# A change to a kernel

A Trainium2 kernel in raw Bass. Each change is traced through the code before it is run; then its result is given, and at the end why.

## The inputs

From the reference program:

~~~python
kernel_name = 'mk_macaron_d1_jaxref_r8_d968ab'
_drawn_inputs = setup_inputs
def setup_inputs(seed: int=0):
    np.random.seed(seed)
    _w = jnp.asarray
    def _L0_attn_setup():
        import jax, jax.numpy as jnp
        import numpy as np
        D_MODEL = 128
        N_HEADS = 4
        N_KV_HEADS = 2
        HEAD_DIM = D_MODEL // N_HEADS
        N_REP = N_HEADS // N_KV_HEADS
        EPS_RMS = 1e-06
        EPS_NORM = 1e-12
        def _rmsnorm(x, w):
            var = jnp.mean(jnp.square(x), axis=-1, keepdims=True)
            return x * jax.lax.rsqrt(var + EPS_RMS) * w
        def _l2norm(x):
            n = jnp.sqrt(jnp.sum(jnp.square(x), axis=-1, keepdims=True))
            return x / jnp.maximum(n, EPS_NORM)
        key = jax.random.key(seed)
        ks = jax.random.split(key, 8)
        B, L = (2, 512)
        s = 0.02
        return {'x': jax.random.normal(ks[0], (B, L, D_MODEL), dtype=jnp.float32), 'norm_w': jnp.ones((D_MODEL,), dtype=jnp.float32), 'Wq': jax.random.normal(ks[1], (D_MODEL, N_HEADS * HEAD_DIM), dtype=jnp.float32) * s, 'Wk': jax.random.normal(ks[2], (D_MODEL, N_KV_HEADS * HEAD_DIM), dtype=jnp.float32) * s, 'Wv': jax.random.normal(ks[3], (D_MODEL, N_KV_HEADS * HEAD_DIM), dtype=jnp.float32) * s, 'Wo': jax.random.normal(ks[4], (N_HEADS * HEAD_DIM, D_MODEL), dtype=jnp.float32) * s, 'gate': jnp.asarray(0.1, dtype=jnp.float32), 'log_temperature': jnp.asarray(np.log(10.0), dtype=jnp.float32)}
    _L0_attn_in = _L0_attn_setup()
    def _L0_ffn_setup():
        import jax, jax.numpy as jnp
        import numpy as np
        DIM = 128
        HIDDEN = 384
        SCALE = 1.0 / 127.0
        def _dequant(w_int, dtype):
            return w_int.astype(dtype) * jnp.asarray(SCALE, dtype)
        key = jax.random.key(seed)
        k_x, k_g, k_u, k_d = jax.random.split(key, 4)
        x = jax.random.normal(k_x, (4, 256, DIM), dtype=jnp.float32)
        w_gate = jax.random.randint(k_g, (HIDDEN, DIM), -127, 128, dtype=jnp.int32)
        w_up = jax.random.randint(k_u, (HIDDEN, DIM), -127, 128, dtype=jnp.int32)
        w_down = jax.random.randint(k_d, (DIM, HIDDEN), -127, 128, dtype=jnp.int32)
        return {'x': x, 'w_gate': w_gate, 'w_up': w_up, 'w_down': w_down}
    _L0_ffn_in = _L0_ffn_setup()
    _d = {'L0_attn_x': _L0_attn_in['x'], 'L0_attn_norm_w': _L0_attn_in['norm_w'], 'L0_attn_Wq': _L0_attn_in['Wq'], 'L0_attn_Wk': _L0_attn_in['Wk'], 'L0_attn_Wv': _L0_attn_in['Wv'], 'L0_attn_Wo': _L0_attn_in['Wo'], 'L0_attn_gate': _L0_attn_in['gate'], 'L0_attn_log_temperature': _L0_attn_in['log_temperature'], 'L0_ffn_w_gate': _L0_ffn_in['w_gate'], 'L0_ffn_w_up': _L0_ffn_in['w_up'], 'L0_ffn_w_down': _L0_ffn_in['w_down']}
    _x0 = _d['L0_attn_x']
    _d['L0_attn_x'] = jax.random.normal(jax.random.fold_in(jax.random.key(seed), 1), (8, 1024, 128), dtype=_x0.dtype)
    del _x0
    return _d
def setup_inputs(seed=0):
    import zlib
    import numpy as np
    out = dict(_drawn_inputs(seed))
    spreads = {'L0_attn_norm_w': (1.0, 0.6)}
    factors = {'L0_attn_Wq': 64.0, 'L0_attn_Wk': 64.0, 'L0_attn_Wv': 64.0, 'L0_attn_Wo': 64.0}
    for name, (base, spread) in spreads.items():
        noise = np.random.default_rng([zlib.crc32(name.encode()), seed]).standard_normal(out[name].shape)
        drawn = base * np.exp(spread * noise) if base else spread * noise
        out[name] = jnp.asarray(drawn.astype(out[name].dtype))
    for name, factor in factors.items():
        out[name] = (out[name] * factor).astype(out[name].dtype)
    return out
~~~

## The kernel

This version passes the check below. Parts that the changes do not touch are left out, as marked.

~~~python
import concourse.bass as bass
from concourse import mybir
from contextlib import ExitStack
dt = mybir.dt
ALU = mybir.AluOpType
ACT = mybir.ActivationFunctionType
AXX = mybir.AxisListType.X
def macaron_kernel(nc, x, norm_w, wq, wk, wv, wo, gate, log_temp, w_gate, w_up, w_down, out):
    f32, f16, bf16, i32 = dt.float32, dt.float16, dt.bfloat16, dt.int32
    P = 128
    B, L, D = x.shape
    HID = w_gate.shape[0]
    NJ = HID // P
# ... lines 14 to 17 left out
    TPC = 4
    CH = TPC * P
    NT = B * L // P
    NC = NT // TPC
# ... lines 22 to 28 left out
    ot = out.rearrange("b l d -> (b l) d").rearrange("(t p) d -> p t d", p=P)
    ctx = ExitStack()
    with ctx:
        def sb(name, shape, d=f32):
            return ctx.enter_context(nc.sbuf_tensor(name, shape, d))
        def sem(name):
            return ctx.enter_context(nc.semaphore(name))
        X = sb("X", [P, NT, D])
# ... lines 37 to 63 left out
        k_ffn = sb("k_ffn", [P, 1])
        k_lim = sb("k_lim", [P, 1])
        k_exp = sb("k_exp", [P, 1])
        k_wo = sb("k_wo", [P, 1])
        gate_t = sb("gate_t", [P, 1])
        lt_t = sb("lt_t", [P, 1])
# ... lines 70 to 76 stand in the diff
        XS = [w_words[:, i * CH:(i + 1) * CH].bitcast(f16).rearrange("p (s t n) -> p s t n", s=2, t=TPC)
              for i in range(2)]
        NW = 1
        WD = sb("WD", [P, NW, P])
        SG = sb("SG", [P, NJ, CH])
        H = [sb(f"H{i}", [P, NJ, CH]) for i in range(2)]
        CUT = CH
        HH = [sb(f"HH{i}", [P, NJ * CH - CUT], f16) for i in range(2)]
        HL = [sb(f"HL{i}", [P, NJ * CH - CUT], f16) for i in range(2)]
# ... lines 86 to 107 left out
        PVS = sb("PVS", [P, 2, CH])
        RD = sb("RD", [P, CH])
# ... lines 110 to 112 left out
        ON = sb("ON", [P, CH])
        OH = sb("OH", [P, CH], f16)
        OL = sb("OL", [P, CH], f16)
        ps = ctx.enter_context(nc.psum_tensor("ps", [P, 8, CH], f32))
        bank = [ps[:, 2 * i:2 * i + 2, :] for i in range(4)]
        G, U = ps[:, 0:NJ, :], ps[:, NJ:2 * NJ, :]
        XP = bank[3][:, 0, :]
        DN = bank[3][:, 1, :].rearrange("p (t d) -> p t d", t=TPC)
        SCORES = bank[0:2]
        PVD = bank[2][:, :, :]
# ... lines 123 to 125 left out
        loads = [(0, 1), (1, 2)] + [(c, c + 2) for c in range(2, NC, 2)]
        s_xin = [sem(f"s_xin{i}") for i in range(len(loads))]
        s_w = [sem(f"s_w{i}") for i in range(3)]
        s_lt, s_gate_in = sem("s_lt"), sem("s_gate_in")
        s_low, s_wtl = sem("s_low"), sem("s_wtl")
        (s_cast, s_wo_in, s_one, s_wready, s_wprep, s_wt, s_wpe, s_kact, s_const, s_hot) = [sem("s_" + n) for n in (
            "cast", "wo_in", "one", "wready", "wprep", "wt", "wpe", "kact", "const", "hot")]
        (s_stat, s_rstd, s_xn, s_xh, s_xl, s_gate, s_up, s_silu, s_h, s_hh, s_hl, s_dn,
         s_res, s_out, s_wd) = [sem("s_" + n) for n in (
            "stat", "rstd", "xn", "xh", "xl", "gate", "up", "silu", "h", "hh", "hl", "dn",
            "res", "out", "wd")]
        (a_stat, a_rstd, a_coef, a_xn, a_y, a_xh, a_xl, a_sq, a_ss, a_inv, a_qn, a_hi, a_h2, a_lo, a_full,
# ... lines 138 to 143 stand in the diff
        def w_part(r):
            lo, hi = w_parts[r]
            return w_bank[r].bitcast(f16).rearrange("p (j n) -> p j n", n=P)[:, 0:hi - lo, :]
        block = ctx.enter_context(nc.Block())
        def drive(eng, step, n, head, tail):
            for i in range(head):
                step(i, i)
            with eng.Fori(0, (n - head - tail) // 2) as it:
                for u in range(2):
                    step(head + u, it * 2 + (head + u))
            for i in range(n - tail, n):
# ... lines 155 to 161 stand in the diff
                    if 0 <= k + off < NC and (op, k + off) not in early:
                        op(k + off, c + off)
            def single(i):
                step(i, i)
                if i in after:
                    after[i]()
            if not loop:
                for i in range(-hi, NC - lo):
                    single(i)
                return
            for i in range(-hi, first):
                single(i)
            with eng.Fori(0, (last - first) // 2) as it:
                for u in range(2):
                    step(first + u, it * 2 + (first + u))
            for i in range(last, NC - lo):
                single(i)
        def tiles(c):
            return X[:, bass.ds(c * TPC, TPC), :] if not isinstance(c, int) else \
                X[:, c * TPC:(c + 1) * TPC, :]
        def tile(c, t):
            if isinstance(c, int):
                return X[:, c * TPC + t, :]
            return X[:, bass.ds(c * TPC + t, 1), :].rearrange("p t d -> p (t d)")
        def o_norm(e, m, first=False):
            e.wait_ge(a_pvc, 2 * m + 2)
            if not first:
                e.wait_ge(a_ol, m)
# ... lines 190 to 195 stand in the diff
            e.wait_ge(a_pvc, 2 * m + 2)
            e.wait_ge(a_ol, m)
# ... lines 198 to 205 stand in the diff
        def o_lo(e, m):
            e.wait_ge(a_oh, m + 1)
            e.tensor_tensor(OL[:, :], ON[:, :], OH[:, :], ALU.subtract).then_inc(a_ol, 1)
        def group(g):
            ph, c = divmod(g, NC)
            return (c if c < 2 else 1 + c // 2) if not ph else NC // 2 + 1 + c // 2
        def loaded(e, c):
            for i, (lo, hi) in enumerate(loads):
                if lo <= c < hi:
                    e.wait_ge(s_xin[i], 16)
        def hidden_16(k):
            return H[k % 2].rearrange("p j n -> p (j n)")[:, CUT:]
        def ffn_dve(e, ph, only=None, after={}, between={}):
            def stats(k, c):
                if ph == 0:
                    loaded(e, c)
                g = c + NC * ph
# ... lines 223 to 227 left out
            def aggregate(k, c):
                e.wait_ge(s_stat, 2 * (c + NC * ph) + 1)
                if ph:
                    e.wait_ge(s_rstd, 3 * group(NC))
# ... lines 232 to 234 left out
            def moments(k, c):
                stats(k, c)
                aggregate(k, c)
            def hidden(k, c):
                g = c + NC * ph
                e.wait_ge(s_silu, g + 1)
                e.wait_ge(s_up, g + 1)
                if k >= 2 or ph:
                    e.wait_ge(s_dn, g - 1)
# ... lines 244 to 257 stand in the diff
                        .then_inc(a_last, 1)
            if only is not None:
                ops = dict(stats=stats, aggregate=aggregate, moments=moments, hidden=hidden)
                for name, c in only:
                    ops[name](c, c)
                return
            early = [(op, c) for c in range(NE if ph else 2)
# ... lines 265 to 271 stand in the diff
                g = c + NC * ph
                r = 3 * group(g)
                var, mean = MV[:, c:c + n, :, 1], MV[:, c:c + n, :, 0]
                rs, nb = RS[:, c:c + n, :], NB[:, c:c + n, :]
                e.wait_ge(s_stat, 2 * (g + n))
                if ph:
                    e.wait_ge(s_xn, NC)
                e.tensor_tensor(nb, mean, minus[:, 0:n, :], ALU.mult)
                e.tensor_tensor(rs, var, eps_ln[:, 0:n, :], ALU.add).then_inc(s_rstd, 1)
# ... lines 281 to 283 left out
                e.tensor_tensor(nb, nb, rs, ALU.mult).then_inc(s_rstd, 1)
            def rstd_first(k, c):
                rstd(k, c, 1)
            def rstd_pair(k, c):
                if c % 2 == 0:
                    rstd(k, c)
            def x_hi(k, c):
                g = c + NC * ph
# ... lines 292 to 294 left out
            def x_lo(k, c):
                e.wait_ge(s_xh, c + NC * ph + 1)
# ... lines 297 to 311 stand in the diff
                    ops[name](c, c)
# ... lines 313 to 320 stand in the diff
                e.wait_ge(s_rstd, 3 * group(g) + 3)
                if k >= 2 or ph:
# ... lines 323 to 327 left out
            def x_hi(k, c):
                g = c + NC * ph
# ... lines 330 to 335 left out
            def silu(k, c):
                g = c + NC * ph
                e.wait_ge(s_gate, g + 1)
                if k >= 1 or ph:
# ... lines 340 to 350 stand in the diff
            if only is not None:
                ops = dict(normalise=normalise, x_hi=x_hi, silu=silu)
                for name, c in only:
                    ops[name](c, c)
# ... lines 355 to 365 stand in the diff
                    for a, (wp, xp) in enumerate(passes):
                        i = e.matmul(out[:, j, :], WT[:, wp, w * NJ + j, :], XT[k % 2][:, xp, :],
                                     start=a == 0, stop=a == len(passes) - 1)
                return i
            def gate_(k, c):
                g = c + NC * ph
# ... lines 372 to 374 left out
                if ph == 0 and k == 0:
                    e.wait_ge(s_wt, 1)
                    if low:
                        e.wait_ge(s_wtl, 2)
                if ph and k == 0:
                    e.wait_ge(a_exp, 2 * NG * B)
                products(k, 0, G).then_inc(s_gate, 1)
            def up(k, c):
                g = c + NC * ph
                if k >= 1 or ph:
                    e.wait_ge(s_h, g)
                if ph == 0 and k == 0:
                    e.wait_ge(s_wt, 2)
# ... lines 388 to 405 stand in the diff
                        e.wait_ge(s_hl, g + 1)
                    elif not wp:
# ... lines 408 to 430 stand in the diff
            return i_
        groups = [(qc, i) for qc in range(QCS) for i in range(TPC * (qc + 1))]
        NG = len(groups)
        G0 = TPC
        USES = {0: [("qkv", 0, 0), ("qkv", 0, 1)], 1: [("qkv", 1, 0), ("qkv", 1, 1)],
                3: [("wo", 1)], 8: [("rows", 0)], 10: [("wo", 0)], 11: [("rows", 1)]}
        MOVED = {0: [], 1: [], 3: USES[0], 4: USES[1]}
# ... lines 438 to 442 left out
        def bank_uses(shift):
            def planned(us):
                return [v for u in us
# ... lines 446 to 451 stand in the diff
                  [(k, u) for k in range(B) for g in range(NG) for u in uses_in(k, g)]
            reads = {a_cp: 0, a_free: 0}
            USE = {}
            for n, (k, u) in enumerate(seq):
                s = a_cp if u[0] == "qkv" else a_free
                reads[s] += 1
                USE[k, u] = (n, s, reads[s])
            in_batch = [u for g in range(NG) for u in uses_in(1, g)]
            PER = {a_cp: sum(u[0] == "qkv" for u in in_batch),
                   a_free: sum(u[0] != "qkv" for u in in_batch), a_full: len(in_batch)}
            def home(n):
                return XP if n < 4 else MB[n % 2]
            def at_batch(s, k, b, v):
                return v if k is None or isinstance(b, int) else v + (b - k) * PER[s]
            def await_full(e, k, b, u):
                n = USE[k, u][0]
                e.wait_ge(a_full, at_batch(a_full, k, b, n + 1))
                return home(n)
            def await_read(e, k, b, u):
                n, s, v = USE[k, u]
                e.wait_ge(s, at_batch(s, k, b, v))
            return uses_in, await_full, await_read, seq, USE, home
# ... lines 474 to 480 stand in the diff
                n = width(g)
                G = b * NG + g
                if k * NG + g >= 1:
                    e.wait_ge(a_exp, 2 * G + hp - 1)
                if hp == 0 and i == 0:
                    e.wait_ge((d_u if shift else d_t)[qc], b * 16 + 16)
                diag = i >= TPC * qc
                for h in range(2):
                    o = SCORES[hp][:, h, 0:n]
                    i_ = e.matmul(o, QKT[k % 2][:, i // TPC, NH + hp, i % TPC * P:(i % TPC + 1) * P],
                                  QKT[k % 2][:, qc, 2 * hp + h, CH - n:CH], start=True, stop=True)
                if diag:
                    for h in range(2):
                        i_ = e.matmul(SCORES[hp][:, h, 0:P], ident16[:, :], causal[:, :], start=False,
                                      stop=True, skip_group_check=True)
                i_.then_inc(a_s, 1)
            def weigh(k, b, g):
                qc, i = groups[g]
                n = width(g)
                G = b * NG + g
                e.wait_ge(a_exp, 2 * G + 2)
                again = i == 0 and k * QCS + qc >= 1
                if again:
                    e.wait_ge(a_pvc, 2 * (b * QCS + qc) - 1)
                done = i >= TPC * qc
                for h in range(NH):
                    v0 = DQ + DK + HD * (h // 2)
                    e.matmul(PVD[HD * h:HD * h + HD, 0, CH - n:CH], V[k % 2][:, i, v0:v0 + HD],
                             PT[g % 2][:, h, 0:n], start=i == 0, stop=done, skip_group_check=True)
                if again:
                    e.wait_ge(a_pvc, 2 * (b * QCS + qc))
# ... lines 512 to 515 left out
                i_.then_inc(a_pv, 1)
            def use(k, b, u):
                rb = 0 if k is None else b + 1 if u[0] != "wo" else b - u[1]
                n = USE[k, u][0]
                dst = home(n)
# ... lines 521 to 524 left out
                if n >= 4:
                    pk, pu = seq[n - 2]
                    if k is None or isinstance(b, int):
                        await_read(e, pk, pk, pu)
                    else:
                        await_read(e, pk, b + (pk - k), pu)
# ... lines 531 to 550 left out
                else:
                    e.wait_ge(a_ol, rb * 2 + u[1] + 1)
                    i_ = project(e, dst)
                i_.then_inc(a_full, 1)
            if first is not None:
                use(None, None, ("qkv",) + first)
                return
            early = [u for k, u in seq if k is None and u[0] != "qkv" and u[:2] != ("m", 1)]
            late = [u for k, u in seq if k is None and u[0] != "qkv" and u not in early]
            e.wait_ge(a_cp, 4)
            e.wait_ge(s_h, NC)
            if shift:
                e.wait_ge(s_res, NC)
                for u in early:
                    use(None, None, u)
            def keep_running(n):
                for _ in range(n):
                    e.matmul(XP, ident16[:, :], WT[:, 0, 0:4, :].rearrange("p j n -> p (j n)"), start=True,
                             stop=True)
            if not shift:
# ... lines 571 to 573 left out
            if not shift:
                keep_running(5)
            def step(k, b):
                for g in range(NG):
                    if g + 1 < NG:
                        scores(k, b, g + 1, 0)
                        scores(k, b, g + 1, 1)
# ... lines 581 to 586 stand in the diff
                            use(None, None, u)
                    if k == 0 and g == 3:
                        e.wait_ge(s_res, NC)
# ... lines 590 to 595 stand in the diff
            _, await_full, await_read, _, _, _ = bank_uses(shift)
            def exps(k, b, g):
                n = width(g)
                G = b * NG + g
                for hp in range(2):
                    e.wait_ge(a_s, 2 * G + hp + 1)
                    if hp == 0 and k * NG + g >= 2:
                        e.wait_ge(a_pv, G - 1)
                    e.activation(PT[g % 2][:, 2 * hp:2 * hp + 2, 0:n], SCORES[hp][:, :, 0:n], ACT.Exp,
                                 scale=k_exp[:, 0:1]).then_inc(a_exp, 1)
            def x_hi(m, half):
# ... lines 607 to 619 left out
            def squares(kk, m, k, b, half):
                await_read(e, k, b, ("qkv", half, 1))
# ... lines 622 to 626 left out
            def stack_hi(m, half):
                e.wait_ge(a_qn, m + 1)
                if not (isinstance(m, int) and m < 2):
                    e.wait_ge((d_u if shift else d_t)[half], (m - half) * 8)
                e.activation(ST[half][:, :, :, 0, :].rearrange("p h t d -> p t h d"),
                             QN[half][:, :, :, :], ACT.Copy).then_inc(a_hi, 1)
            def pv_out(m, G, first=False):
                e.wait_ge(a_pv, G)
                if not first:
                    e.wait_ge(a_on, m)
                for i in range(2):
                    e.activation(PVS[:, i, :], PVD[:, i, :], ACT.Copy).then_inc(a_pvc, 1)
            if first is not None:
                what, half, *c = first
                if what == "v_out":
                    v_out(0, half, None, None, half, *c)
                elif what == "squares":
                    squares(0, half, None, None, half)
                else:
                    stack_hi(half, half)
# ... lines 647 to 653 stand in the diff
                    if g == 0 and k >= 1:
                        pv_out(b * 2 - 1, b * NG)
                    if g == G0 and k >= 1:
                        pv_out(b * 2, b * NG + G0)
                    if g + 1 < NG:
                        exps(k, b, g + 1)
                    elif k + 1 < B:
                        exps(k + 1, b + 1, 0)
                    if g == 2 and k >= 1:
                        o_hi(e, b * 2 - 1)
                    if g == 8:
                        o_hi(e, b * 2)
                    if k == B - 1 and g in HEAD:
                        ffn_act(e, 1, [("normalise", HEAD[g])])
                    if k == 0 and g == G0 - 1:
                        pv_out(0, G0, True)
                    if k + 1 < B:
                        if k == 0 and g == 1:
                            x_hi(3, 1)
# ... lines 673 to 676 left out
                        if g_ in (5, 6):
                            stack_hi(m0 + (g_ == 6), int(g_ == 6))
                    if k + 2 < B and g in (9, 10):
# ... lines 680 to 686 stand in the diff
                rstds_b(m, q)
            def rstds_a(m, q):
                e.wait_ge(a_stat, 2 * m + 2)
                if not (isinstance(m, int) and m < 4):
                    e.wait_ge(a_y, m - 3)
                e.tensor_tensor(rv[q], AMV[q][:, :, 1], eps_ln[:, 0, :], ALU.add).then_inc(a_coef, 1)
                e.wait_ge(a_coef, 5 * m - 9)
                e.tensor_tensor(RMS[q], rv[q], eps_rms[:, :], ALU.mult).then_inc(a_coef, 1)
                e.wait_ge(a_coef, 5 * m - 8)
                e.tensor_tensor(RMS[q], RMS[q], AMV[q][:, :, 1], ALU.add)
                e.tensor_tensor(rv[q], rv[q], nhalf[:, 0, :], ALU.pow).then_inc(a_coef, 1)
            def rstds_b(m, q):
                e.wait_ge(a_coef, 5 * m - 7)
                e.tensor_tensor(RMS[q], RMS[q], nhalf[:, 0, :], ALU.pow).then_inc(a_rstd, 1)
                e.tensor_tensor(A1[q], rv[q], one[:, :], ALU.add).then_inc(a_coef, 1)
                e.tensor_tensor(B1[q], rv[q], AMV[q][:, :, 0], ALU.mult).then_inc(a_coef, 1)
# ... lines 703 to 705 left out
            def x_lo(m, half):
# ... lines 707 to 710 left out
                e.tensor_tensor(AS[half][:, 1, :, :], AN[half][:, :, :], AS[half][:, 0, :, :],
                                ALU.subtract).then_inc(a_xl, 1)
            def stack_lo(m, half):
# ... lines 714 to 717 left out
                e.tensor_tensor(ST[half][:, NH:NQK, :, 1, :], qn[:, NH:NQK, :, :],
                                ST[half][:, NH:NQK, :, 0, :], ALU.subtract).then_inc(a_lo, 1)
# ... lines 720 to 726 left out
            def step(k, b):
                m0 = 2 * (b + 1)
                nxt = k + 1 < B
# ... lines 730 to 750 left out
        def att_dve(e, shift, first=None):
            _, await_full, await_read, _, _, _ = bank_uses(shift)
            def stats(m, c, q):
                if isinstance(m, int) and m < 4:
                    e.wait_ge(s_res, m + 1)
# ... lines 756 to 767 left out
            def normalise(m, c, q, part=(0, TPC)):
# ... lines 769 to 788 left out
            def sums(m, half):
                e.wait_ge(a_sq, m + 1)
                e.tensor_reduce(SS[half][:, :, :], SQ[:, :, :].rearrange("p t (h d) -> p t h d", d=HD),
                                AXX, ALU.add).then_inc(a_ss, 1)
                e.wait_ge(a_ss, 2 * m + 1)
                e.tensor_scalar(SS[half][:, :, :], SS[half][:, :, :], 1.0 / (QSCALE * QSCALE), k_lim[:, 0:1],
                                ALU.mult, ALU.max).then_inc(a_ss, 1)
            def root(done, n, S2, Y, T, rounds=(0, 3)):
                if rounds[0] == 0:
                    e.tensor_scalar(Y.bitcast(i32), S2.bitcast(i32), -0.5, float(0x5f3759df), ALU.mult,
                                    ALU.add).then_inc(done, 1)
                for r in range(*rounds):
                    e.wait_ge(done, n + 3 * r + 1)
                    e.scalar_tensor_tensor(T, Y, -0.5, S2, ALU.mult, ALU.mult).then_inc(done, 1)
                    e.wait_ge(done, n + 3 * r + 2)
                    e.tensor_tensor(T, T, Y, ALU.mult).then_inc(done, 1)
                    e.wait_ge(done, n + 3 * r + 3)
                    e.scalar_tensor_tensor(Y, T, 1.5, Y, ALU.add, ALU.mult).then_inc(done, 1)
# ... lines 807 to 809 left out
            def first_factors(part):
# ... lines 811 to 813 left out
                if part == 0:
                    e.wait_ge(a_stat, 4)
                    e.wait_ge(s_wt, 3)
                    e.tensor_scalar(V1[:, 0, :, :], var, LN_EPS, None, ALU.add).then_inc(a_fac, 1)
# ... lines 818 to 828 left out
                e.tensor_tensor(B4[:, 0:2, :], Y[:, 0, :, :], mean, ALU.mult).then_inc(a_fac, 1)
# ... lines 830 to 845 left out
            def rows(m, k, b, half):
# ... lines 847 to 852 left out
                await_read(e, k, b, ("m", half, NH - 1, TPC - 1, half))
# ... lines 854 to 857 left out
                e.tensor_scalar(st[0], MN[:, :, :], -1.0, None, ALU.mult).then_inc(a_mx, 1)
# ... lines 859 to 861 left out
            def wo_out(k, b, u, c):
                src = await_full(e, k, b, u).rearrange("p (t d) -> p t d", t=TPC)
                e.scalar_tensor_tensor(tiles(c), src, k_wo[:, 0:1], tiles(c), ALU.mult, ALU.add)\
                    .then_inc(a_free, 1)
# ... lines 866 to 899 left out
            def step(k, b):
                m0 = (b + 1) * 2
                nxt = k + 1 < B
                later = k + 2 < B
                q = 2 * (k % 2)
                if later:
                    stats(m0 + 2, m0 + 2, q)
                if k >= 1:
                    o_norm(e, b * 2 - 1)
                if not nxt:
                    ffn_dve(e, 1, [("moments", c) for c in range(4)])
                if later:
                    stats(m0 + 3, m0 + 3, q + 1)
                if nxt:
# ... lines 914 to 916 left out
                if k >= 1:
                    wo_out(k, b, ("wo", 1), b * 2 - 1)
                if nxt:
# ... lines 920 to 923 left out
                if nxt:
# ... lines 925 to 928 left out
                if later:
                    normalise(m0 + 2, m0 + 2, q)
                    normalise(m0 + 3, m0 + 3, q + 1)
                if nxt:
# ... lines 933 to 945 stand in the diff
        def by_heat(e, att, hot, rest=lambda: None):
            with e.If(hot < 1):
                att(e, False)
                rest()
            with e.Else():
                att(e, True)
                rest()
        def turn_ffn(e, ph, c):
            g = c + NC * ph
# ... lines 955 to 967 left out
        def turn(e, shift):
# ... lines 969 to 972 left out
            def qk(m):
                e.wait_ge(a_lo, m + 1)
                e.wait_ge(a_h2, m + 1)
                if m // QCS >= 2:
                    e.wait_ge(a_exp, (m // QCS - 1) * 2 * NG)
# ... lines 978 to 981 left out
            for k in range(B):
                for half in range(2):
                    qk(2 * k + half)
                for half in range(2):
                    if k + 1 < B:
# ... lines 987 to 989 left out
        def _(e):
            e.dma_start(X[:, 0:TPC, :], xt[:, 0:TPC, :]).then_inc(s_xin[0], 16)
# ... lines 992 to 996 left out
            e.dma_start(X[:, TPC:2 * TPC, :], xt[:, TPC:2 * TPC, :]).then_inc(s_xin[1], 16)
            for c in range(NC):
                if 2 + c < len(loads):
                    lo, hi = loads[2 + c]
                    e.dma_start(X[:, lo * TPC:hi * TPC, :], xt[:, lo * TPC:hi * TPC, :])\
# ... lines 1002 to 1005 left out
            hot = is_hot(e)
            def store(c):
                e.wait_ge(s_res, NC + c + 1)
                e.dma_start(ot[:, c * TPC:(c + 1) * TPC, :], X[:, c * TPC:(c + 1) * TPC, :])\
                    .then_inc(s_out, 16)
            def finish():
# ... lines 1012 to 1020 stand in the diff
            e.memset(ident16[:, :], 0.0)
            e.memset(ident32[:, :], 0.0)
# ... lines 1023 to 1039 left out
            ffn_pool(e, 0, [("rstd_first", 0), ("x_lo", 0), ("rstd_first", 1), ("x_lo", 1)])
            def down_weights():
                e.wait_ge(s_wt, 3)
                e.wait_ge(s_wtl, 2)
                e.tensor_tensor(WD[:, :, :], WT[:, 0, 2 * NJ:2 * NJ + NW, :],
                                WT[:, 1, 2 * NJ:2 * NJ + NW, :], ALU.add).then_inc(s_wd, 1)
            def first(*stages):
# ... lines 1047 to 1055 left out
        def _(e):
# ... lines 1057 to 1060 left out
            e.dma_start(qkvo[:, NQKV:], wo).then_inc(s_wo_in, 16)
            e.dma_start(lt_t[:, :], bass.AP(log_temp.tensor, 0, on_all)).then_inc(s_lt, 16)
            e.dma_start(gate_t[:, :], bass.AP(gate.tensor, 0, on_all)).then_inc(s_gate_in, 16)
            e.wait_ge(s_const, 1)
            e.activation(warm[:, :], eps_ln[:, 0, 0:1], ACT.Exp)
            ffn_act(e, 0, [("normalise", 0)])
            e.wait_ge(s_cast, 2)
            ffn_act(e, 0, [("x_hi", 0)])
# ... lines 1069 to 1071 left out
            ffn_act(e, 0, [("normalise", 1)])
            def weights_out(r):
                e.wait_ge(s_wpe, 3 + r)
                lo, hi = w_parts[r]
                e.activation(w16[:, lo:hi, :], w_part(r), ACT.Copy).then_inc(s_wt, 1)
            weights_out(0)
            ffn_act(e, 0, [("x_hi", 1)])
# ... lines 1079 to 1081 left out
            ffn_act(e, 0, [("silu", 0)])
            hot = is_hot(e)
            def first(*stages):
                return lambda: [att_act(e, False, stage) for stage in stages]
            ffn_act(e, 0, None, {13: first(("v_out", 0, 0), ("v_out", 0, 1), ("squares", 0)),
                                 14: first(("v_out", 1, 0)),
                                 15: first(("stack_hi", 0), ("v_out", 1, 1), ("squares", 1))})
            e.activation(warm[:, :], lt_t[:, :], ACT.Exp)
            att_act(e, False, ("stack_hi", 1))
            e.wait_ge(s_wready, 2)
# ... lines 1092 to 1097 stand in the diff
            n = [0]
            def link(i):
# ... lines 1100 to 1102 left out
            ffn_dve(e, 0, [("moments", 0)])
            def cast(lo, hi):
                return e.tensor_copy(w_flt[:, lo:hi, :], w_int[:, lo:hi, :]).then_inc(s_cast, 1)
# ... lines 1106 to 1113 left out
            link(e.tensor_scalar(qkvo[:, 0:NQKV], qkvo[:, 0:NQKV], normw[:, 0:1], None, ALU.mult))
# ... lines 1115 to 1121 left out
            ffn_dve(e, 0, [("moments", 1)])
# ... lines 1123 to 1127 left out
            e.tensor_scalar(m4[:, 3:4], m4[:, 2:3], 2.0, None, ALU.mult).then_inc(s_wprep, 1)
# ... lines 1129 to 1134 left out
            def k_values():
# ... lines 1136 to 1139 left out
                e.tensor_scalar(k_ffn[:, :], k_ffn[:, :], pw[:, 1:2], None, ALU.mult).then_inc(s_wready, 1)
# ... lines 1141 to 1152 left out
            def low_parts():
                for r in range(3, 5):
                    e.wait_ge(s_wpe, 3 + r)
                    lo, hi = w_parts[r]
                    e.tensor_copy(w16[:, lo:hi, :], w_part(r)).then_inc(s_wtl, 1)
# ... lines 1158 to 1163 left out
            def weights_low():
                e.tensor_tensor(QKVO[:, 1, :], qkvo[:, :], QKVO[:, 0, :], ALU.subtract)
                link(e.tensor_scalar(k_lim[:, :], ipw[:, 2:3], ipw[:, 2:3], None, ALU.mult))
            def weights_factors():
                e.wait_ge(s_gate_in, 16)
                e.tensor_scalar(k_wo[:, :], gate_t[:, :], pw[:, 2:3], pw[:, 3:4], ALU.mult, ALU.mult)
                e.tensor_scalar(k_lim[:, :], k_lim[:, :], (L2_MIN / QSCALE) ** 2, 1e-37, ALU.mult, ALU.max)
                e.tensor_scalar(k_exp[:, :], k_exp[:, :], 1.0 / (QSCALE * QSCALE), None, ALU.mult)\
# ... lines 1172 to 1177 left out
            def weights_and_rows():
                weights_low()
                rows("normalise", 0, (0, 2))()
            def factors_and_rows():
                weights_factors()
                rows("stats", 2)()
            ffn_dve(e, 0, None, {-3: low_parts, NC - 1: stage("second")},
                    {3: rows("stats", 0), 4: rows("stats", 1), 5: weights_scaled,
                     6: rows("factors", 0), 7: rows("factors", 1),
                     8: weights_and_rows, 9: rows("normalise", 0, (2, 4)),
                     10: rows("normalise", 1), 11: factors_and_rows, 12: rows("stats", 3),
                     13: stage("sums"), 14: stage("unit"), 15: stage("stack")})
# ... lines 1190 to 1199 stand in the diff
            e.wait_ge(s_const, 2)
            e.wait_ge(s_wprep, 1)
            e.matmul(bank[0][0:4, 0, 0:P], colmax[:, 0:4], ident32[:, :], is_transpose=True,
# ... lines 1203 to 1209 left out
            low = e.value_load(loflag[0:1, 0:1], min_val=0, max_val=1)
            blocks = [(s, j) for s in range(2) for j in range(3 * NJ)]
            def turn_weights(parts):
                for r in parts:
# ... lines 1214 to 1216 left out
                    dst = w_bank[r].bitcast(f16)
                    for a, (s, j) in enumerate(blocks[slice(*w_parts[r])]):
                        i = e.transpose(dst[:, a * P:(a + 1) * P], w_nat[:, s, j, :], ident16[:, :])
                    i.then_inc(s_wpe, 1)
            turn_weights((0, 1))
            hot = is_hot(e)
            def first_projection(*part):
                def project_in():
                    e.wait_ge(s_wready, 2)
                    att_pe(e, False, part)
                return project_in
            def program(has_low):
                if has_low:
                    turn_weights((2, 3, 4))
                ffn_pe(e, 0, has_low, [("gate", 0)])
                if not has_low:
# ... lines 1233 to 1239 stand in the diff
                program(1)
_INS = ["L0_attn_x", "L0_attn_norm_w", "L0_attn_Wq", "L0_attn_Wk", "L0_attn_Wv", "L0_attn_Wo",
        "L0_attn_gate", "L0_attn_log_temperature", "L0_ffn_w_gate", "L0_ffn_w_up", "L0_ffn_w_down"]
# ... lines 1243 to 1260 left out
~~~

## The check

Each version is built for the chip and then run in the instruction-level simulator with its race detector on. The run must end, and the outputs must be finite and agree with the reference within bounds. A version can fail by a data race, a semaphore race, a deadlock, NaN or inf, wrong values, a read of memory that it has not written, or a refusal by the build. The simulator fills memory that was never written with NaN and refuses most reads of bytes that still belong to an earlier tile. The race detector takes semaphore waits and drains, with what follows from them, as order. Queue order serves between TensorE's matmuls and transposes, except in the row-tile case below; on another engine it does not order a compute instruction's write after an earlier compute instruction's read, whatever the distance. It also counts as data races, when nothing orders them, two engines on one PSUM bank and 32-partition quadrant, reads included; two matmuls from different row tiles of one tiling mode into one bank and quadrant; and two Pool instructions in which different Q7 cores both read or both write the same 16 partitions, the cores being counted from each operand's start partition. A wait on an engine's compute instruction covers its earlier compute instructions. Most reads of SBUF or PSUM bytes last written under another tensor's name are refused, padding included.

## Change 1, to the kernel above

~~~diff
--- before.py
+++ after.py
@@ -70,7 +70,7 @@
         bns = sb("bns", [P, TPC, 6])
         MV = sb("MV", [P, NC, TPC, 2])
         RS, NB = [sb(n, [P, NC, TPC]) for n in ("RS", "NB")]
-        NE = 6
+        NE = 10
         XN = [sb(f"XN{i}", [P, TPC, P]) for i in range(2)]
         XT = [sb(f"XT{i}", [P, 2, CH], f16) for i in range(2)]
         w_words = w_int.rearrange("p j n -> p (j n)")
@@ -138,6 +138,7 @@
          a_free, a_cp, a_s, a_exp, a_pv, a_pvc, a_rd, a_on, a_oh, a_ol, a_mx, a_last) = [sem("a_" + n) for n in (
             "stat", "rstd", "coef", "xn", "y", "xh", "xl", "sq", "ss", "inv", "qn", "hi", "h2", "lo",
             "full", "free", "cp", "s", "exp", "pv", "pvc", "rd", "on", "oh", "ol", "mx", "last")]
+        s_half, s_hl_last = sem("s_half"), sem("s_hl_last")
         a_xh0, a_fac = sem("a_xh0"), sem("a_fac")
         d_f, d_x, d_t, d_u = [[sem(f"{n}{i}") for i in range(2)] for n in ("d_f", "d_x", "d_t", "d_u")]
         w16 = WT[:, :, :, :].rearrange("p s j n -> p (s j) n")
@@ -155,7 +156,7 @@
                 step(i, i)
         def pipeline(eng, ops, early=(), after={}, loop=False, end=0):
             lo, hi = min(o for o, _ in ops), max(o for o, _ in ops)
-            first, last = 2 - lo, NC - hi - 2 - end
+            first, last = 8 - lo, NC - hi - 2 - end
             first += (last - first) % 2
             def step(k, c):
                 for off, op in ops:
@@ -190,6 +191,21 @@
             e.reciprocal(RD[:, :], PVS[:, 1, :]).then_inc(a_rd, 1)
             e.wait_ge(a_rd, m + 1)
             e.tensor_tensor(ON[:, :], PVS[:, 0, :], RD[:, :], ALU.mult).then_inc(a_on, 1)
+        def last_pv_out(e):
+            e.wait_ge(a_pv, B * NG)
+            e.wait_ge(a_on, 2 * B - 1)
+            for i in range(2):
+                e.tensor_copy(PVS[:, i, :], PVD[:, i, :]).then_inc(a_pvc, 1)
+        def last_norm(e):
+            m = 2 * B - 1
+            e.wait_ge(a_rd, m + 1)
+            e.tensor_tensor(ON[:, :], PVS[:, 0, :], RD[:, :], ALU.mult).then_inc(a_on, 1)
+        def last_split(e):
+            m = 2 * B - 1
+            e.wait_ge(a_on, m + 1)
+            e.tensor_copy(OH[:, :], ON[:, :]).then_inc(a_oh, 1)
+            e.wait_ge(a_oh, m + 1)
+            e.tensor_tensor(OL[:, :], ON[:, :], OH[:, :], ALU.subtract).then_inc(a_ol, 1)
         def last_reciprocal(e, half):
             m = 2 * B - 1
             cols = slice(half * CH // 2, (half + 1) * CH // 2)
@@ -198,8 +214,6 @@
             i = e.reciprocal(RD[:, cols], PVS[:, 1, cols])
             if half:
                 i.then_inc(a_rd, 1)
-                e.wait_ge(a_rd, m + 1)
-                e.tensor_tensor(ON[:, :], PVS[:, 0, :], RD[:, :], ALU.mult).then_inc(a_on, 1)
         def o_hi(e, m):
             e.wait_ge(a_on, m + 1)
             e.activation(OH[:, :], ON[:, :], ACT.Copy).then_inc(a_oh, 1)
@@ -244,14 +258,33 @@
                 e.scalar_tensor_tensor(H[k % 2][:, :, :], SG[:, :, :], k_isilu[:, 0:1], U,
                                        ALU.mult, ALU.mult).then_inc(s_h, 1)
             def residual(k, c):
+                if ph and k in (NC - 3, NC - 2):
+                    return
+                if ph and k == NC - 1:
+                    for half in range(2):
+                        residual_of(c, DN, 2 * half, 2 * half + 2)
+                    return
+                residual_of(c, DN)
+            def residual_of(c, dn, lo=0, hi=TPC):
                 e.wait_ge(s_dn, c + NC * ph + 1)
-                e.scalar_tensor_tensor(tiles(c), DN, k_ffn[:, 0:1], tiles(c),
-                                       ALU.mult, ALU.add).then_inc(s_res, 1)
+                x_ = tiles(c)[:, lo:hi, :]
+                e.scalar_tensor_tensor(x_, dn[:, lo:hi, :], k_ffn[:, 0:1], x_, ALU.mult, ALU.add).then_inc(s_res, 1)
             def amid(k, c):
                 if k in between:
                     between[k]()
+            def last_h_hi(k, c):
+                if ph and k == NC - 2:
+                    e.wait_ge(s_h, c + NC * ph + 1)
+                    e.tensor_copy(HH[k % 2][:, :], hidden_16(k)).then_inc(s_hh, 1)
+            def last_h_lo(k, c):
+                if ph and k == NC - 1:
+                    residual_of(c - 2, DN)
+                    e.wait_ge(s_hh, c + NC * ph + 1)
+                    e.tensor_tensor(HL[k % 2][:, :], hidden_16(k), HH[k % 2][:, :], ALU.subtract)\
+                        .then_inc(s_hl_last, 1)
+                    residual_of(c - 1, XP.rearrange("p (t d) -> p t d", t=TPC))
             def last_wo_out(k, c):
-                if ph and k == 1:
+                if ph and k == 8:
                     e.wait_ge(a_last, 1)
                     e.scalar_tensor_tensor(tiles(2 * B - 1), XP.rearrange("p (t d) -> p t d", t=TPC),
                                            k_wo[:, 0:1], tiles(2 * B - 1), ALU.mult, ALU.add)\
@@ -265,7 +298,7 @@
                      for op in (stats, aggregate)]
             if ph:
                 early += [(hidden, 0)]
-            pipeline(e, [(0, hidden), (0, amid), (6, stats), (0, last_wo_out), (-1, residual), (6, aggregate)],
+            pipeline(e, [(0, hidden), (0, last_h_hi), (0, amid), (6, stats), (0, last_wo_out), (-1, residual), (6, aggregate), (0, last_h_lo)],
                      early, after)
         def ffn_pool(e, ph, only=None, after={}, between={}):
             def rstd(k, c, n=2):
@@ -297,15 +330,14 @@
                 e.tensor_tensor(XS[k % 2][:, 1, :, :], XN[k % 2][:, :, :], XS[k % 2][:, 0, :, :],
                                 ALU.subtract).then_inc(s_xl, 1)
             def h_lo(k, c):
+                if ph and k == NC - 1:
+                    return
                 e.wait_ge(s_hh, c + NC * ph + 1)
                 e.tensor_tensor(HL[k % 2][:, :], hidden_16(k), HH[k % 2][:, :], ALU.subtract)\
                     .then_inc(s_hl, 1)
             def amid(k, c):
                 if k in between:
                     between[k]()
-            def last_o_lo(k, c):
-                if ph and k == 1:
-                    o_lo(e, 2 * B - 1)
             if only is not None:
                 ops = dict(rstd=rstd, rstd_first=rstd_first, x_hi=x_hi, x_lo=x_lo)
                 for name, c in only:
@@ -313,8 +345,8 @@
                 return
             early = [(rstd_pair, 0), (x_lo, 0), (x_lo, 1)]
             if ph:
-                early = [(rstd_pair, c) for c in range(NE)] + [(x_lo, c) for c in range(3)]
-            pipeline(e, [(0, last_o_lo), (3, x_lo), (0, amid), (0, h_lo), (5, rstd_pair)], early, after)
+                early = [(rstd_pair, c) for c in range(6)] + [(x_lo, c) for c in range(3)]
+            pipeline(e, [(3, x_lo), (0, amid), (0, h_lo), (5, rstd_pair)], early, after)
         def ffn_act(e, ph, only=None, between={}):
             def normalise(k, c):
                 g = c + NC * ph
@@ -340,11 +372,10 @@
                     e.wait_ge(s_h, g)
                 e.activation(SG[:, :, :], G, ACT.Silu, scale=k_silu[:, 0:1]).then_inc(s_silu, 1)
             def h_hi(k, c):
+                if ph and k == NC - 2:
+                    return
                 e.wait_ge(s_h, c + NC * ph + 1)
                 e.activation(HH[k % 2][:, :], hidden_16(k), ACT.Copy).then_inc(s_hh, 1)
-            def last_o_hi(k, c):
-                if ph and k == 1:
-                    o_hi(e, 2 * B - 1)
             def amid(k, c):
                 if k in between:
                     between[k]()
@@ -355,11 +386,11 @@
                 return
             early = [(normalise, 0), (normalise, 1), (x_hi, 0), (x_hi, 1), (silu, 0)]
             if ph:
-                early += [(normalise, 2), (normalise, 3), (x_hi, 2)]
-            pipeline(e, [(0, silu), (0, last_o_hi), (3, normalise), (3, x_hi), (0, amid),
+                early += [(normalise, 2), (x_hi, 2)]
+            pipeline(e, [(0, silu), (3, normalise), (3, x_hi), (0, amid),
                          (0, h_hi)],
                      early)
-        def ffn_pe(e, ph, low, only=None, after={}):
+        def ffn_pe(e, ph, low, only=None, after={}, banks_read=None):
             def products(k, w, out):
                 passes = [(0, 0), (0, 1)] + [(1, 0)] * low
                 for j in range(NJ):
@@ -388,18 +419,30 @@
                 if ph and k == 0:
                     e.wait_ge(a_pvc, 4 * B)
                 products(k, 1, U).then_inc(s_up, 1)
+                if ph and k == NC - 1:
+                    down_of(k - 2, c - 2)
             def down(k, c):
+                if not (ph and k == NC - 3):
+                    down_of(k, c)
+            def down_of(k, c):
                 g = c + NC * ph
                 e.wait_ge(s_h, g + 1)
-                if k >= 1 or ph:
+                if ph and k == 0:
+                    banks_read()
+                if ph and k == NC - 2:
+                    e.wait_ge(a_last, 2)
+                elif ph and k == NC - 1:
+                    e.wait_ge(s_res, g - 1)
+                elif k >= 1 or ph:
                     e.wait_ge(s_res, g)
+                dn = XP.rearrange("p (t d) -> p t d", t=TPC) if ph and k == NC - 2 else DN
                 if ph == 0 and k == 0:
                     e.wait_ge(s_wt, 3)
                     e.wait_ge(s_wd, 1)
                 full = [(t, j) for j in range(NW) for t in range(TPC) if j * CH + t * P < CUT]
                 split = [(t, j) for j in range(NJ) for t in range(TPC) if j * CH + t * P >= CUT]
                 for n, (t, j) in enumerate(full):
-                    e.matmul(DN[:, t, :], H[k % 2][:, j, t * P:(t + 1) * P], WD[:, j, :],
+                    e.matmul(dn[:, t, :], H[k % 2][:, j, t * P:(t + 1) * P], WD[:, j, :],
                              start=n == 0, stop=False, skip_group_check=True)
                 for hp, wp in [(0, 0), (0, 1)][:1 + low] + [(1, 0)]:
                     if hp:
@@ -408,23 +451,26 @@
                         e.wait_ge(s_hh, g + 1)
                     for t, j in split:
                         o = j * CH + t * P - CUT
-                        i = e.matmul(DN[:, t, :], (HH, HL)[hp][k % 2][:, o:o + P],
+                        i = e.matmul(dn[:, t, :], (HH, HL)[hp][k % 2][:, o:o + P],
                                      WT[:, wp, 2 * NJ + j, :], start=False, stop=hp == 1,
                                      skip_group_check=True)
                 i.then_inc(s_dn, 1)
             def last_wo(k, c):
-                if ph and k == 1:
-                    e.wait_ge(a_ol, 2 * B)
-                    project(e, XP).then_inc(a_last, 1)
+                if ph and 4 <= k < 8:
+                    if k == 4:
+                        e.wait_ge(a_ol, 2 * B)
+                    i = project(e, XP, (k - 4,))
+                    if k == 7:
+                        i.then_inc(a_last, 1)
             if only is not None:
                 ops = dict(gate=gate_)
                 for name, c in only:
                     ops[name](c, c)
                 return
-            early = [] if ph else [(gate_, 0)]
+            early = [(gate_, 0)] if ph else [(gate_, 0)]
             pipeline(e, [(1, gate_), (-1, down), (0, last_wo), (1, up)], early, after, True, 0 if ph else 2)
-        def project(e, dst):
-            for t in range(TPC):
+        def project(e, dst, ts=range(TPC)):
+            for t in ts:
                 for a, (o_, wp) in enumerate([(OH, 0), (OL, 0), (OH, 1)]):
                     i_ = e.matmul(dst[:, t * P:(t + 1) * P], o_[:, t * P:(t + 1) * P],
                                   QKVO[:, wp, NQKV:], start=a == 0, stop=a == 2)
@@ -446,6 +492,8 @@
                         for v in ([u] if u[0] != "rows" else row_uses(u[1]) if shift else [])]
             def uses_in(k, g):
                 us = MOVED.get(g, USES.get(g, [])) if k == 0 else USES.get(g, [])
+                if k == B - 1 and g >= NG - 2:
+                    us = USES[10] if g == NG - 1 else []
                 return planned([u for u in us if not (u[0] != "wo" and k == B - 1)
                                 and not (u == ("wo", 1) and k == 0)])
             seq = [(None, u) for u in planned(FIRST) + planned(LATE)] + \
@@ -474,7 +522,7 @@
         def width(g):
             qc, i = groups[g]
             return CH - max(0, i - TPC * qc) * P
-        def att_pe(e, shift, first=None):
+        def att_pe(e, shift, first=None, head=None):
             uses_in, _, await_read, seq, USE, home = bank_uses(shift)
             def scores(k, b, g, hp):
                 qc, i = groups[g]
@@ -581,6 +629,8 @@
                     elif k + 1 < B:
                         scores(k + 1, b + 1, 0, 0)
                         scores(k + 1, b + 1, 0, 1)
+                    else:
+                        head()
                     weigh(k, b, g)
                     if k == 0 and g == 0:
                         for u in late:
@@ -590,6 +640,8 @@
                     for u in uses_in(k, g):
                         use(k, b, u)
             drive(e, step, B, 1, 3)
+        def projections_read(e, shift):
+            await_read = bank_uses(shift)[2]
             for i in (1, 0):
                 await_read(e, B - 1, B - 1, ("wo", i))
         def att_act(e, shift, first=None):
@@ -647,7 +699,7 @@
                 return
             x_hi(2, 0)
             exps(0, 0, 0)
-            HEAD = {5: 0, 6: 1, 8: 2, 10: 3}
+            HEAD = {5: 0, 6: 1, 8: 2}
             def step(k, b):
                 m0 = 2 * (b + 1)
                 for g in range(NG):
@@ -680,7 +732,6 @@
                         x_hi(m0 + 2 + (g == 10), int(g == 10))
             drive(e, step, B, 1, 3)
             e.activation(warm[:, :], lt_t[:, :], ACT.Silu)
-            pv_out(B * 2 - 1, B * NG)
         def att_pool(e, first=None):
             def rstds(m, q):
                 rstds_a(m, q)
@@ -933,13 +984,16 @@
                     rows(m0, k, b, 0)
                 if not nxt:
                     ffn_dve(e, 1, [("moments", c) for c in range(4, NE)])
-                wo_out(k, b, ("wo", 0), b * 2)
+                if nxt:
+                    wo_out(k, b, ("wo", 0), b * 2)
                 if later:
                     add_norm(m0 + 2, m0 + 2, q)
                     add_norm(m0 + 3, m0 + 3, q + 1)
                 if nxt:
                     rows(m0 + 1, k, b, 1)
             drive(e, step, B, 1, 3)
+            last_pv_out(e)
+            wo_out(B - 1, B - 1, ("wo", 0), 2 * B - 2)
         def is_hot(e):
             e.wait_ge(s_hot, 1)
             return e.value_load(hotflag[0:1, 0:1], min_val=0, max_val=1)
@@ -1012,9 +1066,12 @@
                 for c in range(NC + 4):
                     if c < NC:
                         turn_ffn(e, 1, c)
-                    if c >= 4:
+                    if 4 <= c < NC + 3:
                         store(c - 4)
+                e.wait_ge(s_res, 2 * NC + 1)
+                e.dma_start(ot[:, NT - 2:NT, :], X[:, NT - 2:NT, :]).then_inc(s_out, 16)
                 e.wait_ge(s_out, NC * 16)
+                e.wait_ge(s_half, 16)
             by_heat(e, turn, hot, finish)
         @block.gpsimd
         def _(e):
@@ -1092,6 +1149,8 @@
             def finish():
                 ffn_act(e, 1, [("silu", 0)])
                 ffn_act(e, 1)
+                e.wait_ge(s_res, 2 * NC)
+                e.dma_start(ot[:, NT - 4:NT - 2, :], X[:, NT - 4:NT - 2, :]).then_inc(s_half, 16)
             by_heat(e, att_act, hot, finish)
         @block.vector
         def _(e):
@@ -1190,10 +1249,10 @@
             stage("third")()
             hot = is_hot(e)
             def finish():
+                ffn_dve(e, 1, [("hidden", 0)])
                 last_reciprocal(e, 0)
-                ffn_dve(e, 1, [("hidden", 0)])
-                last_reciprocal(e, 1)
-                ffn_dve(e, 1)
+                ffn_dve(e, 1, None, {}, {1: lambda: last_reciprocal(e, 1), 2: lambda: last_norm(e),
+                                            3: lambda: last_split(e)})
             by_heat(e, att_dve, hot, finish)
         @block.tensor
         def _(e):
@@ -1233,7 +1292,12 @@
                     turn_weights((2, 3, 4))
                 ffn_pe(e, 0, has_low, None, {11: first_projection(0, 0), 12: first_projection(0, 1),
                                              13: first_projection(1, 0), 14: first_projection(1, 1)})
-                by_heat(e, att_pe, hot, lambda: ffn_pe(e, 1, has_low))
+                def head():
+                    ffn_pe(e, 1, has_low, [("gate", 0)])
+                def attention(e_, shift):
+                    att_pe(e_, shift, None, head)
+                    ffn_pe(e_, 1, has_low, None, {}, lambda: projections_read(e_, shift))
+                by_heat(e, attention, hot)
             with e.If(low < 1):
                 program(0)
             with e.Else():
~~~

### Trace

1. The hunks in order.
 - `NE` goes from 6 to 10 (early phase-1 moments).
 - New semaphores `s_half` and `s_hl_last`.
 - `pipeline`: `first` is `8 - lo`.
 - `last_pv_out`, `last_norm`, `last_split` on `PVS`, `RD`, `ON`, `OH`, `OL`. `last_reciprocal` loses its multiply.
 - `ffn_dve`: residuals 13 to 15 are rearranged. New `last_h_hi` (`HH`, `s_hh`) and `last_h_lo` (`HL`, `s_hl_last`). `last_wo_out` moves to k 8.
 - `ffn_pool`: `h_lo` skips phase-1 k 15, and `last_o_lo` is gone. `ffn_act`: `h_hi` skips k 14, and `last_o_hi` is gone.
 - `ffn_pe`: down 13 moves after up 15, down 14 goes to `XP` (bank 6), and `last_wo` is spread over k 4 to 7.
 - Batch 7's ("wo", 0) moves to group 11, `head()` precedes the last `weigh`, and `projections_read` is split off.
 - ACT's `HEAD` shrinks and its last `pv_out` is gone, the DVE tail grows, and the last store is halved (`s_half`).

2. Constants: B=8, NC=16, TPC=4, CH=512, NJ=3, NG=12. `G` is banks 0-2, `U` 3-5, `XP` 6, `DN` 7. For PE in phase 1, lo=-1 and hi=1, so first=9 and last=13. Trips -1 to 8 and 13 to 16 are unrolled, and 9 to 12 are looped. In phase 0, last=11, so 9 and 10 are looped and the `after` keys 11 to 14 stay unrolled. `last_wo` at 4 to 7 and the special k 13 to 15 all fall outside the loop.

3. Can `head()` overwrite scores still being read? Gate 0 waits `e.wait_ge(a_exp, 2 * NG * B)`, 192, meaning all exps. The last pair was issued by ACT at group 10 and needs `a_pv` 94, which `weigh` of G=93 has given. No cycle, and banks 0-2 are free. Some of the gate's XT waits are left out.

4. Is the last `PVS` copy ordered? `last_pv_out` waits `a_pv` 96 and `a_on` 15. The latter covers DVE's earlier reads of `PVS`, and through them `a_pvc` 30, so its increments to 31 and 32 follow ACT's. `up` 0 waits `a_pvc` 32 before writing banks 4 and 5. Closed.

5. Do `last_norm` and `last_split` overwrite `ON`, `OH`, `OL` under a reader? `last_reciprocal` waits `a_ol` 15, covering Pool's read of `ON` and ACT's earlier `OH` write. PE's reads of `OH` and `OL` for ("wo", 0) end before `a_full`, which `wo_out(B - 1, B - 1, ("wo", 0), ...)` awaits on DVE beforehand. Inside `last_split`, `a_on` 16 and `a_oh` 16 separate write from read. PE at k 4 waits `a_ol` 16, given by DVE at k 3, so that chain advances.

6. `XP`: `banks_read()` runs in down 0 at trip 1, ahead of `last_wo` at trip 4. DVE reads `XP` at k 8 after `a_last` 1. Down 14 waits `a_last` 2 before refilling it. Stats of chunk 15 fall at trip 9, after that accumulation in issue order; the waits of `stats` itself are left out.

7. Does `s_hh` get mixed increments? DVE's increment for k 14 brings 31. `hidden` 14 waits `s_silu` 31, an ACT instruction issued after `h_hi` 13, so 30 has been reached. ACT's `h_hi` 15 waits `s_h` 32, issued on DVE after `last_h_hi`. The values 30, 31, 32 are in order. `HH[0]` is free because `hidden` 14 also waited `s_dn` 29, down 12.

8. Residual tail. Trip 14 on PE: gate 15, up 15 (needs `s_h` 31), then down 13, which waits `s_res` 29, given by residual 12 at DVE trip 13. `s_dn` becomes 30, and `hidden` 15, waiting `s_dn` 30, can go. At DVE trip 15, `last_h_lo` runs residual 13, raising `s_res` to 30. Down 15 waits `e.wait_ge(s_res, g - 1)` with g=31, that is 30, so `DN` has been read. This part proceeds.

9. Who feeds the low half of down 15? Pool's `h_lo` now has `if ph and k == NC - 1: return`, so `.then_inc(s_hl, 1)` runs 16 times in phase 0 and for k 0 to 14 in phase 1: 16 + 15 = 31. DVE's replacement writes `HL[1]` and does `.then_inc(s_hl_last, 1)`, a different semaphore.

10. What does `down_of` wait for? The pass list always ends in `[(1, 0)]`, so hp=1 is reached, and under `if hp:` stands `e.wait_ge(s_hl, g + 1)`. Is that line altered? The hunk starting at old line 388 spans 18 lines, ending at 405 with `if hp:`. The next hunk starts at 408 with `e.wait_ge(s_hh, g + 1)`. In the new file the first ends at 448 and the next starts at 451, so the two lines between, `e.wait_ge(s_hl, g + 1)` and `elif not wp:`, are unchanged.

11. With k=15, g=15+16=31, so PE waits for `s_hl` 32. For k=14 the wait is 31, which Pool's `h_lo` 14 supplies. For k=15 the total stays at 31, the only printed increment of `s_hl` is the one in `h_lo`, and no printed line waits on `s_hl_last`. PE therefore stops inside down 15 before its HL pass, and `s_dn` stays at 31.

12. The consequences: DVE's `residual` 15 waits `s_dn` 32. ACT's last store waits `s_res` 32, and the sync queue waits `s_res` 33. DVE reaches only 31, with residual 14 from `XP`. Those three stand still behind PE. Both the hot and the cold branch, with low 0 or 1, use the same `down_of`, so no branch avoids it.

13. Other places, briefly. Output counts would agree: 15 whole stores and one half on `s_out` make 256, plus `s_half` 16. `NE` of 10 touches chunks up to 9, whose projections end before batch 7. The other `then_inc` sites have matching waits.

14. Ranking: the orderings traced above close, apart from left-out lines. The `s_hl` wait for 32 against a supply of 31 is certain on every schedule, since it is a count and not a timing. The forecast is that the run stops with PE waiting in the last down projection.

Verdict before the run: it deadlocks (chance of passing: 3 in 100).

### Result

The version deadlocked.

~~~text
DeadlockException: Deadlock detected!
simulate(): machine quiescent with 23 timeline(s) still parked — deadlock:
  The program has branches, so an instruction said to be still to come may never run.
  Core 0: PE is stuck at I-10350 (Matmult, kernel.p
~~~

## Trying a fix

Step 11 found this fault. The message's "Core 0: PE is stuck at I-10350 (Matmult" fits its wait for `s_hl` 32 against a supply of 31. The message is cut before naming any semaphore. The repair must make PE's last low pass wait for `s_hl_last` 1.

~~~diff
--- before.py
+++ after.py
@@ -447,5 +447,8 @@
                 for hp, wp in [(0, 0), (0, 1)][:1 + low] + [(1, 0)]:
                     if hp:
-                        e.wait_ge(s_hl, g + 1)
+                        if ph and k == NC - 1:
+                            e.wait_ge(s_hl_last, 1)
+                        else:
+                            e.wait_ge(s_hl, g + 1)
                     elif not wp:
                         e.wait_ge(s_hh, g + 1)
~~~

PE at k 15 now waits for the increment that covers DVE's write of `HL[1]`; DVE issues it after `s_dn` 30 and `s_hh` 32, so no cycle forms. Pool's 31 increments still serve every other `down_of`. Raising `s_hl` from DVE instead would leave 32 unordered after Pool's 31. The remaining risk is a race in the rearranged tail or attention handover, behind left-out waits, that the deadlock hid. Chance of passing: 82 in 100.

The patched version passed the check.

The run confirms that `s_hl` 32 was the blocking count and that no second fault shows in the rearranged tail. It cures the fault: PE's read of `HL[1]` is now ordered after DVE's write, and nothing of the change is given up. No other printed wait needs the same mend. The forecast's point about raising `s_hl` from DVE was not run, no hunk was tested alone, and the patched version was not run on a chip.

## Why change 1 failed

The rule comes from the code: a wait for a count that the increments cannot reach ends in a deadlock on every schedule. Before the change Pool's `h_lo` raised `s_hl` for each k of both phases, 32 times, so the last wait was met. A chip would hang too; the Trainium skill's hang guide lists unsatisfiable semaphore waits as a cause. Not run there.

The trace in hindsight. Steps 9 to 11 decided it and hold, with the two lines that the diff does not show recovered from the hunk headers and the printed kernel text. Recounts of `first` 9, `last` 13, `a_exp` 192 and 15 × 16 + 16 = 256 agree. Steps 3 and 6 rested in part on left-out waits (XT, `stats`), and step 13's matching waits were asserted broadly. The patched version keeps the other changed lines, so the simulator accepts those orderings there.

To carry over. When a change drops an increment of a semaphore or moves it to another semaphore, count what is left of the old semaphore's increments against every wait for it, and look for a wait on the new one wherever a consumer reads what the moved producer writes.
